# Macaron block: routed-LoRA half feed-forwards around rotary sliding-window grouped-query attention

A Trainium2 kernel in Tile, and a series of changes to it. Each change is traced through the code, then its result is given.

The kernel runs two halves of four 128-token tiles through a half-weighted feed-forward with a top-2 routed LoRA, then causal attention over a 128-key window, then the feed-forward again. The query and key projections and most of the value and output projections are Strassen-Winograd products: seven block products per matrix product, with operand sums on GpSimd or VectorE and recombination by PSUM accumulation and VectorE additions. Attention goes through 32 units (half, key group, batch); each unit packs 4 heads by 32 queries into 128 partitions, and `scores` of the next unit are issued while the present one is finished. PSUM has two tags of four banks, `mm` for products and `s` for scores, transposes and the product with `ar_sb`; most temporaries and raw weights have one slot. Semaphores are generated from the tile accesses, and `tc.manual_schedule` keeps the named engines in written order.

## The inputs

The reference program's inputs, by name, type and shape:

~~~text
L0_attn_x: float32 [4, 256, 512]
L0_attn_wq: float32 [512, 4096]
L0_attn_wk: float32 [512, 1024]
L0_attn_wv: float32 [512, 1024]
L0_attn_wo: float32 [4096, 512]
L0_ffn_W_base: float32 [512, 512]
L0_ffn_b_base: float32 [512]
L0_ffn_W_router: float32 [8, 512]
L0_ffn_lora_A: float32 [8, 16, 512]
L0_ffn_lora_B: float32 [8, 512, 16]
~~~

## The kernel

This version passes the check below.

~~~python
from collections import deque
from contextlib import ExitStack
import numpy as np
import concourse.bass as bass
import concourse.tile as tile
from concourse import mybir
from concourse.bass import ts
from concourse.masks import make_identity
from concourse._compat import with_exitstack
F32 = mybir.dt.float32
AF = mybir.ActivationFunctionType
ALU = mybir.AluOpType
AX = mybir.AxisListType
P = 128
B, S, D = 4, 256, 512
T = B * S
NT = T // P
NH, NKV, HD = 32, 8, 128
G = NH // NKV
E, R = 8, 16
KC = D // P
NHALF = 2
TH = T // NHALF
TPH = NT // NHALF
BPH = B // NHALF
BLK = 32
NB = P // BLK
EPS = 1e-5
SCALING = 32.0 / 16.0
SM_SCALE = HD ** -0.5
NEG = -3.0e38
@with_exitstack
def macaron_kernel(
    ctx: ExitStack,
    tc: tile.TileContext,
    x: bass.AP,
    wq: bass.AP,
    wk: bass.AP,
    wv: bass.AP,
    wo: bass.AP,
    w_base: bass.AP,
    b_base: bass.AP,
    w_ar: bass.AP,
    w_b: bass.AP,
    cos: bass.AP,
    sin: bass.AP,
    out: bass.AP,
):
    nc = tc.nc
    const = ctx.enter_context(tc.tile_pool(name="const", bufs=1))
    sb = ctx.enter_context(tc.tile_pool(name="sb", bufs=2))
    ps = ctx.enter_context(tc.tile_pool(name="ps", bufs=2, space=bass.MemoryType.PSUM))
    def mm_bank(name):
        return ps.tile([P, 512], F32, tag="mm", bufs=4, name=name)
    def score_bank(name):
        return ps.tile([P, 512], F32, tag="s", bufs=4, name=name)
    xt = [const.tile([P, D], F32, tag=f"x{t}", name=f"x{t}") for t in range(NT)]
    def load_x(*ts_):
        for t in ts_:
            nc.sync.dma_start(out=xt[t], in_=x[ts(t, P), :])
    load_x(0, 1)
    ar_sb = const.tile([P, KC, E * R + E], F32, name="ar_sb")
    nc.sync.dma_start(out=ar_sb, in_=w_ar.rearrange("(c p) f -> p c f", p=P))
    load_x(2, 3)
    wb_sb = const.tile([P, KC, D], F32, name="wb_sb")
    nc.sync.dma_start(out=wb_sb, in_=w_base.rearrange("(c p) f -> p c f", p=P))
    half_bias = const.tile([P, D], F32, name="half_bias")
    nc.sync.dma_start(out=half_bias, in_=b_base.partition_broadcast(P))
    load_x(4, 5, 6, 7)
    lb_sb = const.tile([E * R, D], F32, name="lb_sb")
    nc.sync.dma_start(out=lb_sb, in_=w_b)
    cos_sb = const.tile([HD, S], F32, name="cos_sb")
    nc.sync.dma_start(out=cos_sb, in_=cos[:, :S])
    sin_sb = const.tile([HD, S], F32, name="sin_sb")
    nc.sync.dma_start(out=sin_sb, in_=sin[:, :S])
    weights = {}
    def load_k(h, g):
        wk_g = sb.tile([P, KC, 2 * HD], F32, tag="wk", bufs=1, name=f"wk_{h}_{g}")
        nc.sync.dma_start(
            out=wk_g, in_=wk[:, ts(g // 2, 2 * HD)].rearrange("(c p) f -> p c f", p=P)
        )
        weights["k", h, g] = wk_g
    def load_q(h, g):
        wq_g = sb.tile([P, KC, G * HD], F32, tag="wq", bufs=1, name=f"wq_{h}_{g}")
        nc.sync.dma_start(out=wq_g, in_=wq[:, ts(g, G * HD)].rearrange("(c p) f -> p c f", p=P))
        weights["q", h, g] = wq_g
    def load_v(h, g):
        wv_g = sb.tile([P, KC, 2 * HD], F32, tag="wv", bufs=1, name=f"wv_{h}_{g}")
        nc.sync.dma_start(
            out=wv_g, in_=wv[:, ts(g // 2, 2 * HD)].rearrange("(c p) f -> p c f", p=P)
        )
        weights["v", h, g] = wv_g
    def sums_a(a11, a12, a21, a22, s1, s2, s4):
        for dst, p, q, op in (
            (s1, a21, a22, ALU.add), (s2, s1, a11, ALU.subtract),
            (s4, a12, s2, ALU.subtract), (a21, a11, a21, ALU.subtract),
        ):
            nc.gpsimd.tensor_tensor(dst, p, q, op)
        return a11, a12, s4, a22, s1, s2, a21
    def sums_b(b11, b12, b21, b22, t1, t2, t3, t4):
        for dst, p, q in ((t3, b22, b12), (t1, b12, b11), (t2, b22, t1), (t4, b21, t2)):
            nc.gpsimd.tensor_tensor(dst, p, q, ALU.subtract)
        return b11, b21, b22, t4, t1, t2, t3
    def sum_weights(kind, h, g):
        w = weights[kind, h, g]
        n = w.shape[-1] // 2
        new = sb.tile([P, 3, 2, n], F32, tag=f"w{kind}s", bufs=1, name=f"w{kind}s_{h}_{g}")
        weights[kind + "s", h, g] = sums_a(
            w[:, :2, :n], w[:, 2:, :n], w[:, :2, n:], w[:, 2:, n:], *(new[:, i] for i in range(3))
        )
    def load_o(h, g):
        wo_g = sb.tile([P, G, D], F32, tag="wo", name=f"wo_{h}_{g}")
        nc.sync.dma_start(out=wo_g, in_=wo[ts(g, G * HD), :].rearrange("(c p) f -> p c f", p=P))
        weights["o", h, g] = wo_g
    def sum_o_weights(h, g):
        w = weights["o", h, g]
        new = sb.tile([P, 3, 2, D // 2], F32, tag="wos", bufs=1, name=f"wos_{h}_{g}")
        t1 = w[:, :2, D // 2 :]
        if (h, g) == groups[-1]:
            t1 = sb.tile([P, 3, 2, D // 2], F32, tag="wqs", bufs=1, name=f"wot_{h}_{g}")[:, 0]
        weights["os", h, g] = sums_b(
            w[:, :2, : D // 2], w[:, :2, D // 2 :], w[:, 2:, : D // 2], w[:, 2:, D // 2 :],
            t1, *(new[:, i] for i in range(3)),
        )
    eps = const.tile([P, 1], F32, name="eps")
    nc.gpsimd.memset(eps, EPS)
    root = const.tile([P, 1], F32, name="root")
    nc.scalar.activation(root, eps, AF.Sqrt)
    ident = const.tile([P, P], F32, name="ident")
    make_identity(nc, ident)
    idle = ps.tile([P, KC, P], F32, tag="s", bufs=4, name="idle")
    for n in range(21):
        nc.tensor.transpose(idle[:, n % KC, :], ident, ident)
    def by_heads(dst, make):
        make(dst, 0)
        other = sb.tile(list(dst.shape), F32, tag="by_heads", bufs=1, name=f"{dst.name}_hi")
        for j in range(1, G):
            make(other, j * BLK)
            nc.gpsimd.tensor_copy(dst[ts(j, BLK), :], other[ts(j, BLK), :])
    def fill_mask(dst, row):
        nc.gpsimd.memset(dst, 0.0)
        nc.gpsimd.affine_select(
            out=dst, in_=dst, compare_op=ALU.is_ge,
            fill=NEG, base=P - BLK - row, pattern=[[-1, P]], channel_multiplier=1,
        )
    mask = const.tile([P, P], F32, name="mask")
    by_heads(mask, fill_mask)
    def fill_pick(dst, row):
        nc.gpsimd.memset(dst, 1.0)
        nc.gpsimd.affine_select(
            out=dst, in_=dst, compare_op=ALU.is_ge,
            fill=0.0, base=P - BLK - row, pattern=[[-1, P + BLK]], channel_multiplier=1,
        )
    pick = const.tile([P, P + BLK], F32, name="pick")
    by_heads(pick, fill_pick)
    def picked(p):
        n = (2 * p + 2) * BLK
        w = pick[:, P - BLK - 2 * p * BLK :][:, :n].bitcast(mybir.dt.int32).unsqueeze(1)
        return bass.AP(tensor=w.tensor, offset=w.offset, ap=[w.ap[0], [-BLK, 2], w.ap[2]])
    probs = const.tile([P, 2 * NB, P], F32, name="probs")
    for e in range(NB - 1):
        nc.gpsimd.memset(probs[:, e, (e + 1) * BLK :], 0.0)
    old = const.tile([P, NB, BLK], F32, name="old")
    nc.gpsimd.memset(old, 1.0)
    nc.gpsimd.affine_select(
        out=old, in_=old, compare_op=ALU.is_gt,
        fill=0.0, base=0, pattern=[[-BLK, NB], [-1, BLK]], channel_multiplier=1,
    )
    new = const.tile([P, NB, BLK], F32, name="new")
    nc.gpsimd.tensor_scalar(new, old, -1.0, 1.0, ALU.mult, ALU.add)
    rank = const.tile([P, E], F32, name="rank")
    for e in range(E):
        nc.gpsimd.memset(rank[:, e : e + 1], float(E - e))
    nc.gpsimd.tensor_scalar(half_bias, half_bias, 0.5, None, ALU.mult)
    moments = {}
    def measure(t, tag):
        stats = sb.tile([P, nc.vector.BN_STATS_DIM], F32, tag="stats", bufs=4, name=f"st_{tag}_{t}")
        nc.vector.bn_stats(stats, xt[t])
        mv = sb.tile([P, nc.vector.BN_AGGR_DIM], F32, tag="mv", bufs=4, name=f"mv_{tag}_{t}")
        nc.vector.bn_aggr(mv, stats)
        std = sb.tile([P, 1], F32, tag="std", bufs=4, name=f"sd_{tag}_{t}")
        nc.scalar.activation(std, mv[:, 1:2], AF.Sqrt, bias=eps)
        moments[tag, t] = mv, std
    def scale(t, tag):
        if (tag, t) not in moments:
            measure(t, tag)
        mv, std = moments[tag, t]
        rstd = sb.tile([P, 1], F32, tag="rstd", bufs=4, name=f"rs_{tag}_{t}")
        nc.vector.reciprocal(rstd, std)
        xc = sb.tile([P, D], F32, tag="xc", bufs=3, name=f"xc_{tag}_{t}")
        if tag == "f1":
            shift = sb.tile([P, 1], F32, tag="shift", bufs=4, name=f"sh_{tag}_{t}")
            nc.vector.scalar_tensor_tensor(shift, mv[:, 0:1], -1.0, rstd, ALU.mult, ALU.mult)
            nc.scalar.activation(xc, xt[t], AF.Identity, bias=shift, scale=rstd)
        else:
            nc.vector.tensor_scalar(xc, xt[t], mv[:, 0:1], rstd, ALU.subtract, ALU.mult)
        moments[tag, t] = xc
    def norm(t, xn, i, tag, scaled=False):
        if not scaled:
            scale(t, tag)
        xc = moments[tag, t]
        pt = ps.tile([P, KC, P], F32, tag="s", bufs=4, name=f"pt_{tag}_{t}")
        for c in range(KC):
            nc.tensor.transpose(pt[:, c, :], xc[:, ts(c, P)], ident)
        nc.scalar.copy(xn[:, :, ts(i, P)], pt)
    def route(t0, n_tiles, hl, tag):
        def small(n, name):
            return sb.tile([P, n_tiles, n], F32, tag=name, bufs=1, name=f"{name}_{tag}_{t0}")
        def wide(a):
            return a.to_broadcast([P, n_tiles, E])
        logits = hl[:, :, E * R :]
        rk = rank.unsqueeze(1).to_broadcast([P, n_tiles, E])
        m1, m2, r1, r2 = (small(1, n) for n in ("m1", "m2", "r1", "r2"))
        l1, k1, s1, l2, k2, s2, pe = (small(E, n) for n in ("l1", "k1", "s1", "l2", "k2", "s2", "pe"))
        den = small(1, "den")
        v = nc.vector
        v.tensor_reduce(m1, logits, AX.X, ALU.max)
        v.tensor_tensor(l1, logits, wide(m1), ALU.subtract)
        nc.scalar.activation(pe, l1, AF.Exp)
        v.scalar_tensor_tensor(k1, l1, 0.0, rk, ALU.is_equal, ALU.mult)
        v.tensor_reduce(r1, k1, AX.X, ALU.max)
        v.tensor_tensor(s1, k1, wide(r1), ALU.is_equal)
        v.scalar_tensor_tensor(l2, s1, NEG, l1, ALU.mult, ALU.add)
        v.tensor_reduce(m2, l2, AX.X, ALU.max)
        v.tensor_tensor(k2, l2, wide(m2), ALU.is_equal)
        v.tensor_tensor(k2, k2, rk, ALU.mult)
        v.tensor_reduce(r2, k2, AX.X, ALU.max)
        v.tensor_tensor(s2, k2, wide(r2), ALU.is_equal)
        v.tensor_tensor(s1, s1, s2, ALU.add)
        v.tensor_tensor(pe, pe, s1, ALU.mult)
        v.tensor_reduce(den, pe, AX.X, ALU.add)
        v.reciprocal(den, den)
        v.scalar_tensor_tensor(pe, pe, SCALING, wide(den), ALU.mult, ALU.mult)
        for i in range(n_tiles):
            ha = hl[:, i, : E * R].rearrange("p (e r) -> p e r", e=E)
            nc.gpsimd.tensor_tensor(ha, ha, pe[:, i, :].unsqueeze(2).to_broadcast([P, E, R]), ALU.mult)
    def ffn(tiles, tag, then):
        n, t0 = len(tiles), tiles[0]
        xf, po, state = {}, {}, {}
        def x_of(i, c):
            return xf[i // 2][:, c, ts(i % 2, P)]
        def enter(i, scaled=False):
            if i % 2 == 0:
                xf[i // 2] = sb.tile(
                    [P, KC, 2 * P], F32, tag="oT", bufs=4, name=f"xn_{tag}_{tiles[i]}"
                )
            norm(tiles[i], xf[i // 2], i % 2, tag, scaled)
        def look(i):
            measure(tiles[i], tag)
        def shape(i):
            scale(tiles[i], tag)
        def turn(i):
            enter(i, scaled=True)
        def narrow(i):
            t = tiles[i]
            if i == 0:
                state["hl"] = sb.tile([P, TPH, E * R + E], F32, tag="hl", name=f"hl_{tag}_{t0}")[:, :n, :]
            pa = score_bank(f"pa_{tag}_{t}")
            for c in range(KC):
                nc.tensor.matmul(
                    pa[:, : E * R + E], x_of(i, c), ar_sb[:, c, :],
                    start=(c == 0), stop=(c == KC - 1),
                )
            nc.scalar.copy(state["hl"][:, i, :], pa[:, : E * R + E])
            nc.gpsimd.tensor_tensor(xt[t], xt[t], half_bias, ALU.add)
        def shares():
            route(t0, n, state["hl"], tag)
        def base(i, chunks=range(KC)):
            if chunks[0] == 0:
                po[i] = mm_bank(f"po_{tag}_{tiles[i]}")
            for c in chunks:
                nc.tensor.matmul(po[i], x_of(i, c), wb_sb[:, c, :], start=(c == 0), stop=False)
        def gated():
            hl = state["hl"]
            pt = ps.tile([P, n, P], F32, tag="s", bufs=4, name=f"ph_{tag}_{t0}")
            for i in range(n):
                nc.tensor.transpose(pt[:, i, :], hl[:, i, : E * R], ident)
            state["ht"] = sb.tile([P, TPH, P], F32, tag="ht", bufs=1, name=f"ht_{tag}_{t0}")
            nc.scalar.copy(state["ht"][:, :n, :], pt)
        def leave(i):
            out, t = po.pop(i), tiles[i]
            nc.tensor.matmul(out, state["ht"][:, i, :], lb_sb, start=False, stop=True)
            nc.vector.scalar_tensor_tensor(xt[t], out, 0.5, xt[t], ALU.mult, ALU.add)
            then(t)
        steps = {
            "M": look, "X": shape, "T": turn, "N": enter, "A": narrow, "R": shares, "G": gated,
            "B": base, "H": lambda i: base(i, range(KC // 2)), "K": lambda i: base(i, range(KC // 2, KC)),
            "L": leave,
        }
        return lambda s: steps[s[0]](*(int(i) for i in s[1:]))
    qT, kT, vS, xs, z, total = {}, {}, {}, {}, {}, {}
    def rope(dst, src, name, view=lambda t: t, later=None):
        a = sb.tile([HD, TH], F32, tag="ra", name=f"ra_{name}")
        b = sb.tile([HD, TH], F32, tag="rb", name=f"rb_{name}")
        half, n = HD // 2, TH // S
        def twice(t):
            return t.rearrange("p (n s) -> p n s", n=n)
        def angle(t):
            return t.unsqueeze(1).to_broadcast([t.shape[0], n, S])
        nc.vector.tensor_tensor(twice(a), twice(src), angle(cos_sb), ALU.mult)
        for o, i in ((0, half), (half, 0)):
            nc.vector.tensor_tensor(
                twice(b[o : o + half, :]), twice(src[i : i + half, :]),
                angle(sin_sb[o : o + half, :]), ALU.mult,
            )
        def close():
            nc.gpsimd.tensor_tensor(dst, view(a), view(b), ALU.add)
        close() if later is None else later.append(close)
    def sum_tokens(h, *engines):
        sums = sb.tile([P, 4, 2, S], F32, tag="xs", bufs=1, name=f"xs_{h}")
        (b11, b12), (b21, b22) = ((xa[h][:, c : c + 2, :S], xa[h][:, c : c + 2, S:]) for c in (0, 2))
        t1, t2, t3, t4 = (sums[:, i] for i in range(4))
        xs[h] = (b11, b21, b22, t4, t1, t2, t3)
        return {
            n: lambda engine=engine, ops=ops: engine.tensor_tensor(*ops, ALU.subtract)
            for n, engine, ops in zip(
                range(1, 5), engines,
                ((t1, b12, b11), (t2, b22, t1), (t3, b22, b12), (t4, b21, t2)),
            )
        }
    def add(dst, bank, other):
        nc.vector.tensor_tensor(dst, bank, other, ALU.add)
    def temp(name, at):
        return sb.tile([HD, TH], F32, tag=name, bufs=1, name=f"{name}_{at}")
    def queries(h, g, copy, later=None):
        state = {}
        qT[h, g] = sb.tile([HD, BPH, S // BLK, G, BLK], F32, tag="qT", name=f"qT_{h}_{g}")
        def product(n, bank=None):
            w, x = weights["qs", h, g][n - 1], xs[h][n - 1]
            new = bank is None
            if new:
                bank = mm_bank(f"q{n}_{h}_{g}")
            for j in range(2):
                for c in range(2):
                    nc.tensor.matmul(
                        bank[:, ts(j, S)], w[:, c, ts(j, HD)], x[:, c, :],
                        start=(new and j == 0 and c == 0), stop=(c == 1), skip_group_check=True,
                    )
            return bank
        def turn(b, j, src, later=None):
            rope(
                qT[h, g][:, b, :, j : j + 2, :], src, f"q_{h}_{g}_{b}_{j}",
                lambda t: t.rearrange("p (j e q) -> p e j q", j=2, q=BLK), later,
            )
        def first():
            state["p1"] = product(1)
            state["p1c"] = temp("p1c", f"q_{h}_{g}")
            copy(state["p1c"], state["p1"])
        def sixth():
            state["p6"], state["u2"] = product(6), temp("u2", f"q_{h}_{g}")
            add(state["u2"], state["p6"], state["p1c"])
        def seventh():
            state["p7"], state["v1"] = product(7), temp("v1", f"q_{h}_{g}")
            add(state["v1"], state["p7"], state["u2"])
        def fifth():
            state["p5"] = product(5)
            add(state["p6"], state["p5"], state["v1"])
            turn(1, 2, state["p6"])
        def second():
            turn(0, 0, product(2, state["p1"]))
        def fourth():
            bank = product(4, state["p7"])
            add(bank, bank, state["u2"])
            turn(0, 2, bank)
        def third():
            product(3, state["p5"])
            add(state["p5"], state["p5"], state["u2"])
            turn(1, 0, state["p5"], later)
        return {"1": first, "2": second, "3": third, "4": fourth, "5": fifth, "6": sixth, "7": seventh}
    def keys(h, g):
        x, w = xs[h], weights["ks", h, g]
        banks = [mm_bank(f"k{n}_{h}_{g}").rearrange("p (b s) -> p b s", b=BPH) for n in range(2)]
        (c11, c12), (c21, c22) = ((bank[:, 0, :], bank[:, 1, :]) for bank in banks)
        p1c, u2, v1 = (temp(n, f"k_{h}_{g}")[:, :S] for n in ("p1c", "u2", "v1"))
        def product(n, dst, start=False):
            for c in range(2):
                nc.tensor.matmul(
                    dst, w[n - 1][:, c, :], x[n - 1][:, c, :],
                    start=(start and c == 0), stop=(c == 1), skip_group_check=True,
                )
        for i in range(2):
            kT[h, g + i] = sb.tile([HD, TH], F32, tag="kT", bufs=3, name=f"kT_{h}_{g + i}")
        def first():
            product(1, c11, True)
            nc.scalar.copy(p1c, c11)
            product(6, c22, True)
        def both():
            add(u2, c22, p1c)
        def second():
            product(5, c12)
            add(v1, c12, u2)
            product(7, c21)
            add(c22, c21, v1)
        def others():
            product(2, c11)
            product(4, c21)
            add(c21, c21, u2)
            rope(kT[h, g + 1], banks[1].rearrange("p b s -> p (b s)"), f"k_{h}_{g + 1}")
            product(3, c12)
            add(c12, c12, u2)
            rope(kT[h, g], banks[0].rearrange("p b s -> p (b s)"), f"k_{h}_{g}")
        return first, both, second, others
    def project_values(h, g):
        x, w = xs[h], weights["vs", h, g]
        dst = sb.tile([P, TPH, 2 * HD], F32, tag="v", name=f"v_{h}_{g}")
        vS[h, g] = dst
        banks = [mm_bank(f"v{n}_{h}_{g}").rearrange("p (b i f) -> p b i f", b=BPH, i=2) for n in range(2)]
        (c11, c12), (c21, c22) = ((bank[:, 0], bank[:, 1]) for bank in banks)
        (v11, v12), (v21, v22) = (
            (dst[:, :2, cols], dst[:, 2:, cols]) for cols in (slice(0, HD), slice(HD, 2 * HD))
        )
        p1c, u2, v1 = (
            temp(n, f"v_{h}_{g}")[:, :S].rearrange("p (i f) -> p i f", i=2) for n in ("p1c", "u2", "v1")
        )
        def product(n, bank, start=False):
            for i in range(2):
                for c in range(2):
                    nc.tensor.matmul(
                        bank[:, i, :], x[n - 1][:, c, ts(i, P)], w[n - 1][:, c, :],
                        start=(start and i == 0 and c == 0), stop=(c == 1), skip_group_check=True,
                    )
        def first():
            product(1, c11, True)
            nc.scalar.copy(p1c, c11)
            product(6, c22, True)
        def both():
            add(u2, c22, p1c)
        def second():
            product(5, c12)
            add(v1, c12, u2)
            product(7, c21)
            add(v22, c21, v1)
        def others():
            product(2, c11)
            product(4, c21)
            add(v21, c21, u2)
            product(3, c12)
            nc.scalar.copy(v11, c11)
            add(v12, c12, u2)
        return first, both, second, others
    def project_v(h, g, i):
        if i == 0:
            vS[h, g] = sb.tile([P, TPH, 2 * HD], F32, tag="v", name=f"v_{h}_{g}")
        pv = mm_bank(f"pv_{h}_{g}_{i}")
        for c in range(KC):
            nc.tensor.matmul(
                pv[:, : 2 * HD], xa[h][:, c, ts(i, P)], weights["v", h, g][:, c, :],
                start=(c == 0), stop=(c == KC - 1),
            )
        nc.scalar.copy(vS[h, g][:, i, :], pv[:, : 2 * HD])
    def scores(h, g, b):
        o = b * S
        q, k = qT[h, g][:, b], kT[h, g]
        pr = probs
        mx = sb.tile([P, 2 * NB], F32, tag="mx", bufs=3, name=f"mx_{h}_{g}_{b}")
        sm = sb.tile([P, 2 * NB], F32, tag="sm", bufs=3, name=f"sm_{h}_{g}_{b}")
        pa = score_bank(f"sa_{h}_{g}_{b}").rearrange("p (c k) -> p c k", k=P)
        for e in range(NB):
            n = (e + 1) * BLK
            nc.tensor.matmul(pa[:, e, :n], q[:, e], k[:, o : o + n], start=True, stop=True)
        for e in range(NB):
            n = (e + 1) * BLK
            nc.vector.tensor_tensor_reduce(
                pr[:, e, :n], pa[:, e, :n], mask[:, P - n :], SM_SCALE, -3.4e38,
                ALU.add, ALU.max, mx[:, e : e + 1],
            )
        pairs = []
        for p in range(NB // 2):
            pb = score_bank(f"sb_{h}_{g}_{b}_{p}")
            for r in range(2):
                m = 2 * p + r
                at = r * P + m * BLK
                nc.tensor.matmul(
                    pb[:, at : at + P + BLK], q[:, NB + m],
                    k[:, o + m * BLK : o + m * BLK + P + BLK], start=True, stop=True,
                )
            w = picked(p)
            n = w.shape[-1]
            pb = pb.rearrange("p (r k) -> p r k", k=P)
            nc.vector.copy_predicated(pb[:, :2, :n], w, pb[:, 1:3, :n])
            pb = pb[:, :2, :]
            nc.vector.tensor_reduce(mx[:, NB + 2 * p : NB + 2 * p + 2], pb, AX.X, ALU.max)
            pairs.append(pb)
        return pr, mx, sm, pairs, f"{h}_{g}_{b}"
    def exponentials(pr, mx, sm, pairs, name):
        nm = sb.tile([P, 2 * NB], F32, tag="nm", bufs=3, name=f"nm_{name}")
        nc.vector.tensor_scalar(nm[:, :NB], mx[:, :NB], -1.0, None, ALU.mult)
        nc.vector.tensor_scalar(nm[:, NB:], mx[:, NB:], -SM_SCALE, None, ALU.mult)
        for n in range(2 * NB):
            keys_of = min(n + 1, NB) * BLK
            src, scale = (
                (pr[:, n, :], 1.0) if n < NB else (pairs[(n - NB) // 2][:, n % 2, :], SM_SCALE)
            )
            nc.scalar.activation(
                pr[:, n, :keys_of], src[:, :keys_of], AF.Exp, bias=nm[:, n : n + 1], scale=scale,
                accum_out=sm[:, n : n + 1],
            )
    def normalize(pr, sm):
        nc.vector.reciprocal(sm, sm)
        for n in range(0, 2 * NB, NB):
            w = pr[:, n : n + NB, :]
            nc.gpsimd.tensor_tensor(
                w, w, sm[:, n : n + NB].unsqueeze(2).to_broadcast([P, NB, P]), ALU.mult
            )
    def transposes(h, g, b, pr):
        def turn(n0, name):
            pt = ps.tile([P, NB, G, BLK], F32, tag="s", bufs=4, name=f"{name}_{h}_{g}_{b}")
            for e in range(NB):
                nc.tensor.transpose(pt[:, e, :, :], pr[:, n0 + e, :], ident)
            return pt
        p0 = sb.tile([P, NB, G, BLK], F32, tag="p0", bufs=1, name=f"p0_{h}_{g}_{b}")
        nc.scalar.copy(p0, turn(0, "t0"))
        pt = turn(NB, "t1")
        parts = []
        for n, w in enumerate((old, new)):
            part = sb.tile([P, NB, G, BLK], F32, tag=f"p1{n}", bufs=1, name=f"p1{n}_{h}_{g}_{b}")
            nc.vector.tensor_tensor(
                part, pt, w.unsqueeze(2).to_broadcast([P, NB, G, BLK]), ALU.mult
            )
            parts.append(part)
        return p0, parts
    def values(h, g, b, p0, p1):
        oT = sb.tile([HD, G, S], F32, tag="oT", bufs=4, name=f"oT_{h}_{g}_{b}")
        v = vS[h, g - g % 2]
        cols = ts(g % 2, HD)
        for i, parts in enumerate(([p0], p1)):
            po = mm_bank(f"o{'ab'[i]}_{h}_{g}_{b}")
            for n, part in enumerate(parts):
                nc.tensor.matmul(
                    po, v[:, 2 * b + n, cols], part, start=(n == 0), stop=(n == len(parts) - 1)
                )
            nc.scalar.copy(
                oT[:, :, ts(i, P)].rearrange("p j (e q) -> p e j q", e=NB),
                po.rearrange("p (e j q) -> p e j q", e=NB, j=G),
            )
        return oT
    def outputs(h, g, b, oT):
        t = h * TPH + 2 * b
        new = sb.tile([HD, 3, 2, P], F32, tag="oTs", name=f"oTs_{h}_{g}_{b}")
        lhs = sums_a(
            oT[:, :2, :P], oT[:, 2:, :P], oT[:, :2, P:], oT[:, 2:, P:], *(new[:, i] for i in range(3))
        )
        if g == 0:
            for n in (16, 75):
                z[n, b] = sb.tile([P, D], F32, tag=f"z{n}", name=f"z{n}_{h}_{b}")
        def product(which, dst):
            py = mm_bank(f"y_{h}_{g}_{b}_{which[0]}")
            for i, n in enumerate(which):
                for c in range(2):
                    nc.tensor.matmul(
                        py[:, ts(i, D // 2)], lhs[n - 1][:, c, :], weights["os", h, g][n - 1][:, c, :],
                        start=(i == 0 and c == 0), stop=(c == 1), skip_group_check=True,
                    )
            if g == 0 and dst in (16, 75):
                nc.scalar.copy(z[dst, b], py)
            elif dst in (16, 75):
                end = (h, g + (b == BPH - 1)) == groups[-1] or (g == NKV - 1)
                nc.vector.tensor_tensor(py if end else z[dst, b], py, z[dst, b], ALU.add)
                if end:
                    total[dst, b] = py
                    if dst == 16:
                        nc.scalar.copy(z[dst, b], py)
            else:
                dst = xt[t + dst][:, : len(which) * D // 2]
                nc.vector.tensor_tensor(dst, py[:, : len(which) * D // 2], dst, ALU.add)
        return [
            lambda which=which, dst=dst: product(which, dst)
            for which, dst in (((4,), 1), ((1, 6), 16), ((2, 3), 0), ((7, 5), 75))
        ]
    def add_sums(h, b):
        t = h * TPH + 2 * b
        s16, s75, z16 = total[16, b], total[75, b], z[16, b]
        x0, x1 = xt[t], xt[t + 1]
        lo, hi = slice(0, D // 2), slice(D // 2, D)
        for dst, other in (
            (s16[:, hi], z16[:, lo]), (x0, s16), (s75[:, lo], z16[:, lo]), (s75[:, lo], z16[:, hi]),
            (x0[:, hi], s75[:, hi]), (x1, s75), (x1[:, hi], s75[:, lo]),
        ):
            nc.vector.tensor_tensor(dst, other, dst, ALU.add)
    def out_project(h, g, b, i, oT):
        t = h * TPH + 2 * b + i
        py = mm_bank(f"y_{g}_{t}")
        for j in range(G):
            nc.tensor.matmul(
                py, oT[:, j, ts(i, P)], weights["o", h, g][:, j, :], start=(j == 0), stop=(j == G - 1)
            )
        nc.vector.tensor_tensor(xt[t], py, xt[t], ALU.add)
    groups = [(h, g) for h in range(NHALF) for g in range(NKV)]
    units = [(h, g, b) for h, g in groups for b in range(BPH)]
    load_k(*groups[0])
    load_q(*groups[0])
    load_v(*groups[0])
    load_o(*groups[0])
    xa = [None] * NHALF
    def norm_attn(t, scaled=False):
        h, i = divmod(t, TPH)
        if i == 0:
            xa[h] = sb.tile([P, KC, TH], F32, tag="xa", name=f"xa_{h}")
        norm(t, xa[h], i, "a", scaled)
    def store(t):
        nc.sync.dma_start(out=out[ts(t, P), :], in_=xt[t])
    def tiles(h, b0, n):
        t0 = h * TPH + 2 * b0
        return list(range(t0, t0 + 2 * n))
    behind = deque()
    def norm_later(t):
        if t >= TPH:
            behind.append(t)
        measure(t, "a")
    halves = [ffn(tiles(h, 0, BPH), "f1", norm_later) for h in range(NHALF)]
    ctx.enter_context(
        tc.manual_schedule(engines={mybir.EngineType.Pool, mybir.EngineType.Activation})
    )
    in_order = ctx.enter_context(ExitStack())
    in_order.enter_context(
        tc.manual_schedule(engines={mybir.EngineType.PE, mybir.EngineType.DVE})
    )
    def attn(step):
        t = int(step[1:])
        if step[0] == "X":
            scale(t, "a")
        else:
            norm_attn(t, scaled=True)
    for h, order in (
        (0, "M0 M1 X0 X1 T0 T1 M2 A0 X2 M3 A1 T2 X3 B0 T3 A2 A3"), (1, "M0 M1 X0 X1"), (0, "B1"),
        (1, "T0 T1 M2 M3 X2"), (0, "R B2"), (1, "X3 T2"), (0, "B3"), (1, "T3"), (0, "G"),
        (1, "A0 A1 A2 A3"), (0, "L0 L1"), (1, "R"), (0, "L2 L3"), (None, "X0 X1 X2"), (1, "B0 B1 B2"),
        (None, "T0 T1 X3"), (1, "G"), (None, "T2 T3"),
    ):
        for step in order.split():
            (attn if h is None else halves[h])(step)
    tokens = sum_tokens(0, *(nc.vector,) * 4)
    for step in (1, 2, 3, 4):
        tokens[step]()
    sum_weights("k", *groups[0])
    sum_weights("q", *groups[0])
    for step in "L0 L1 B3".split():
        halves[1](step)
    first, both, second, others = keys(*groups[0])
    ends = []
    steps = queries(*groups[0], nc.scalar.copy, ends)
    first()
    both()
    for step in "L2 L3".split():
        halves[1](step)
    steps["1"]()
    second()
    others()
    load_k(*groups[2])
    for step in ("6", "7", "2", 0, "4", "5", 1, "3"):
        project_v(0, 0, step) if step in (0, 1) else steps[step]()
        if step == "4":
            load_q(*groups[1])
    sum_weights("q", *groups[1])
    ends.pop()()
    load_o(*groups[1])
    late, slow = deque(), {}
    def run(queue, n):
        for _ in range(min(n, len(queue))):
            queue.popleft()()
    loose = {
        9: ("", "", "", "", "0M0 0M1 1M0 1M1"), 5: ("", "", "", "", "0X0 0X1"), 4: ("0T0 0T1", "0A0 0A1", "", "0R"),
        3: ("0B0", "0B1", "0G 1X0 1X1"), 2: ("0L0 0L1 1T0 1T1", "1A0 1A1", "", "1R"),
        1: ("1B0 1B1", "", "1G 1L0 1L1"),
    }
    def fill(left, place):
        for step in (*loose.get(left, ()), "", "", "", "", "")[place].split():
            slow[int(step[0])](step[1:])
    last = units[-1]
    ahead = scores(*units[0])
    exponentials(*ahead)
    for u, (h, g, b) in enumerate(units):
        n = groups.index((h, g)) + 1
        left = len(units) - u
        if left == 3:
            in_order.close()
        if left < 4:
            normalize(ahead[0], ahead[2])
        fill(left, 0)
        parts = []
        def turn(at=(h, g, b), pr=ahead[0]):
            parts.extend(transposes(*at, pr))
        if b == 0 and n < len(groups):
            order = {0: "1n6kv2754t3w", 4: "1yn6a27cy5d4yte3yw"}.get(len(late), "1yyyynyw62754t3")
            steps = queries(*groups[n], nc.scalar.copy if len(late) == 5 else nc.vector.tensor_copy, ends)
            steps |= {
                "y": lambda: run(late, 1), "n": lambda: normalize(ahead[0], ahead[2]),
                "w": lambda: sum_o_weights(h, g), "v": lambda: project_v(0, 0, 2),
                "k": lambda: sum_weights("k", *groups[2]), "a": lambda: fill(left, 1),
                "t": turn, "c": None, "d": None, "e": None,
            }
            if g == NKV - 2 and h + 1 < NHALF:
                more_tokens = sum_tokens(h + 1, *(nc.gpsimd, nc.vector) * 2)
                steps |= {"c": more_tokens[3], "d": more_tokens[1], "e": more_tokens[2]}
            for step in order:
                if steps[step]:
                    steps[step]()
            ends.pop()()
        elif b == 1 and n + 1 < len(groups):
            both, second, others = begun
            both()
            run(late, 1)
            if g == NKV - 2 and h + 1 < NHALF:
                more_tokens[4]()
            second()
            normalize(ahead[0], ahead[2])
            if n % 2 == 1:
                sum_weights("v", *groups[n + 1])
            others()
            fill(left, 4)
            turned = [behind.popleft() for _ in range(2 if behind and n % 2 == 0 else 0)]
            for t in turned:
                scale(t, "a")
            if n % 2 == 0 and n + 2 < len(groups):
                sum_weights("k", *groups[n + 2])
            if n % 2 == 1 and n + 3 < len(groups):
                load_k(*groups[n + 3])
            elif n % 2 == 0 and n + 2 < len(groups):
                load_v(*groups[n + 2])
            run(late, len(late) - 1)
            for t in turned:
                norm_attn(t, scaled=True)
        else:
            run(late, len(late))
            fill(left, 1)
        if b == 1 and n + 1 < len(groups):
            sum_weights("q", *groups[n + 1])
        if b == 0 and n + 1 < len(groups):
            load_q(*groups[n + 1])
        if b == 0 and 1 < n < len(groups):
            load_o(*groups[n])
        if not parts:
            turn()
        fill(left, 2)
        run(late, len(late) - 1)
        if left > 1:
            ahead = scores(*units[u + 1])
        combine = late.popleft() if g == NKV - 1 and b == 1 and left > 1 else None
        run(late, len(late))
        if (h, g) == groups[-1] and b == 0:
            sum_o_weights(h, g)
        if u == 0:
            project_v(0, 0, 3)
            load_v(*groups[2])
        oT = values(h, g, b, *parts)
        if b == 0 and n + 1 < len(groups):
            first, *begun = keys(*groups[n + 1]) if n % 2 == 1 else project_values(*groups[n])
            first()
        if left > 1:
            exponentials(*ahead)
            if left == 2:
                nc.scalar.activation(root, eps, AF.Sqrt)
            if combine:
                combine()
            late.extend(outputs(h, g, b, oT))
        fill(left, 3)
        if (h, g) == groups[-1]:
            if b == 0:
                late.append(lambda: add_sums(h, 0))
        elif g == NKV - 1:
            late.append(lambda h=h, b=b: add_sums(h, b))
            slow[b] = ffn(tiles(h, b, 1), "f2", store)
        elif (h, g) == groups[-2] and b == BPH - 1:
            late.append(lambda h=h, b=b: add_sums(h, b))
    f2 = [ffn(tiles(last[0], b, 1), "f2", store) for b in range(BPH)]
    for n, order in (
        (0, "N0 N1"), (None, 0), (None, 1), (0, "A0 A1 R B0"), (1, "N0"), (0, "B1"),
        (1, "N1 A0 A1 R"), (0, "G L0 L1"), (1, "B0 G H1 L0 K1 L1"),
    ):
        if n is None:
            out_project(*last, order, oT)
        else:
            for step in order.split():
                f2[n](step)
def kernel(**inputs):
    import concourse.bacc as _bacc
    import concourse.tile as _tile
    from concourse import mybir as _mybir
    from concourse.bass_utils import run_bass_kernel_spmd as _run
    a = {n: np.asarray(v) for n, v in inputs.items()}
    lora_a = a["L0_ffn_lora_A"].reshape(E * R, D)
    half = HD // 2
    freq = np.float32(10000.0) ** (-np.arange(half, dtype=np.float32) / np.float32(half))
    ang = freq[:, None] * np.arange(S, dtype=np.float32)[None, :]
    cos = np.tile(np.cos(ang), (2, TH // S))
    sin = np.tile(np.concatenate([-np.sin(ang), np.sin(ang)]), (1, TH // S))
    host = {
        "x": a["L0_attn_x"].reshape(T, D),
        "wq": a["L0_attn_wq"],
        "wk": a["L0_attn_wk"],
        "wv": a["L0_attn_wv"],
        "wo": a["L0_attn_wo"],
        "w_base": a["L0_ffn_W_base"].T,
        "b_base": a["L0_ffn_b_base"],
        "w_ar": np.concatenate([lora_a, a["L0_ffn_W_router"]]).T,
        "w_b": a["L0_ffn_lora_B"].transpose(0, 2, 1).reshape(E * R, D),
        "cos": cos.astype(np.float32),
        "sin": sin.astype(np.float32),
    }
    nc = _bacc.Bacc("TRN2", target_bir_lowering=False, num_devices=1)
    arrays, args = {}, []
    for name, v in host.items():
        v = np.ascontiguousarray(v)
        arrays[f"in_{name}_dram"] = v
        args.append(
            nc.dram_tensor(f"in_{name}_dram", v.shape, _mybir.dt.from_np(v.dtype), kind="ExternalInput").ap()
        )
    args.append(nc.dram_tensor("out_0_dram", (T, D), F32, kind="ExternalOutput").ap())
    with _tile.TileContext(nc) as tc:
        macaron_kernel(tc, *args)
    r = _run(nc, [arrays], core_ids=[0])
    return r.results[0]["out_0_dram"].reshape(B, S, D)
~~~

## The check

Each version is built for the chip and then run in the instruction-level simulator with its race detector on. The run must end, and the outputs must be finite and agree with the reference within bounds. A version can fail by a data race (a PSUM bank conflict among them), a semaphore race, a deadlock, NaN or inf, wrong values, a read of memory that it has not written, or a refusal by the build. The simulator fills memory that was never written with NaN and refuses most reads of bytes that still belong to an earlier tile. Tile gives a tile its slot at its first write; tiles of one tag take their slots in the order in which the code first writes them, while other ready work may be reordered; a deadlock over slots is found when the kernel is built.

## Change 1, to the kernel above

~~~diff
--- before.py
+++ after.py
@@ -129,19 +129,18 @@
     ident = const.tile([P, P], F32, name="ident")
     make_identity(nc, ident)
     idle = ps.tile([P, KC, P], F32, tag="s", bufs=4, name="idle")
-    for n in range(21):
+    for n in range(16):
         nc.tensor.transpose(idle[:, n % KC, :], ident, ident)
     def by_heads(dst, make):
         make(dst, 0)
-        other = sb.tile(list(dst.shape), F32, tag="by_heads", bufs=1, name=f"{dst.name}_hi")
-        for j in range(1, G):
-            make(other, j * BLK)
-            nc.gpsimd.tensor_copy(dst[ts(j, BLK), :], other[ts(j, BLK), :])
-    def fill_mask(dst, row):
+        other = sb.tile([P, P], F32, tag="by_heads", bufs=1, name=f"{dst.name}_hi")
+        make(other, -BLK)
+        nc.gpsimd.tensor_copy(dst[BLK:, :], other[BLK:, :])
+    def fill_mask(dst, base):
         nc.gpsimd.memset(dst, 0.0)
         nc.gpsimd.affine_select(
             out=dst, in_=dst, compare_op=ALU.is_ge,
-            fill=NEG, base=P - BLK - row, pattern=[[-1, P]], channel_multiplier=1,
+            fill=NEG, base=base + BLK, pattern=[[-1, P]], channel_multiplier=1,
         )
     mask = const.tile([P, P], F32, name="mask")
     by_heads(mask, fill_mask)
~~~

The change drops the idle transposes from 21 to 16, gives `by_heads` one `[P, P]` buffer and one copy of rows `BLK` onward, and recasts `fill_mask` around `base`. Two things are to be checked: whether `mask[:, P - n :]` in `scores` admits for each row exactly the keys up to its position, and whether `by_heads` builds `pick` with a buffer and argument that suit `fill_pick`.

`scores` reads `mask[:, P - n :]` with `n = (e + 1) * BLK`, so key c is mask column c + 96 - 32e. Query i of head j must see keys up to 32e + i, which is mask column 96 + i. `make(dst, 0)` now keeps columns up to 32 + i in rows 0 to 31, 64 short; `make(other, -BLK)` keeps columns up to 32j + i, right only for j = 3. Those are wrong values, which only a run would meet.

`fill_pick` still spans `P + BLK` = 160 columns and still takes its argument as `row`, while `other` has 128 columns. That call, `by_heads(pick, fill_pick)`, is traced after `by_heads(mask, fill_mask)`.

In the mask call, `nc.gpsimd.tensor_copy(dst[BLK:, :], other[BLK:, :])` names partitions 32 to 127, which is 96 partitions from start 32. An engine operand that starts at partition 32 may cover at most 32. The build refuses this copy before it reaches `pick`.

Verdict: the build refuses it.

Result: the version was refused by the build.

~~~text
AssertionError: TensorCopy input 0 (mask_118_hi_123) accesses 96 partitions starting at partition 32; an SBUF/PSUM operand of a non-DMA instruction must start at partition 0 (up to 128 partitions), 64 (up to 64) or 32 or 96 (up to 32)
  line 809, in kernel: macaron_kernel(tc, *args)
  line 146, in macaron_kernel: by_heads(mask, fill_mask)
  line 138, in by_heads: nc.gpsimd.tensor_copy(dst[BLK:, :], other[BLK:, :])
~~~

## Change 2, to the kernel above

~~~diff
--- before.py
+++ after.py
@@ -90,13 +90,13 @@
             out=wv_g, in_=wv[:, ts(g // 2, 2 * HD)].rearrange("(c p) f -> p c f", p=P)
         )
         weights["v", h, g] = wv_g
-    def sums_a(a11, a12, a21, a22, s1, s2, s4):
+    def sums_a(a11, a12, a21, a22, s2, s3, s4):
         for dst, p, q, op in (
-            (s1, a21, a22, ALU.add), (s2, s1, a11, ALU.subtract),
-            (s4, a12, s2, ALU.subtract), (a21, a11, a21, ALU.subtract),
+            (s3, a11, a21, ALU.subtract), (a21, a21, a22, ALU.add),
+            (s2, a21, a11, ALU.subtract), (s4, a12, s2, ALU.subtract),
         ):
             nc.gpsimd.tensor_tensor(dst, p, q, op)
-        return a11, a12, s4, a22, s1, s2, a21
+        return a11, a12, s4, a22, a21, s2, s3
     def sums_b(b11, b12, b21, b22, t1, t2, t3, t4):
         for dst, p, q in ((t3, b22, b12), (t1, b12, b11), (t2, b22, t1), (t4, b21, t2)):
             nc.gpsimd.tensor_tensor(dst, p, q, ALU.subtract)
@@ -623,36 +623,37 @@
             norm_attn(t, scaled=True)
     for h, order in (
         (0, "M0 M1 X0 X1 T0 T1 M2 A0 X2 M3 A1 T2 X3 B0 T3 A2 A3"), (1, "M0 M1 X0 X1"), (0, "B1"),
-        (1, "T0 T1 M2 M3 X2"), (0, "R B2"), (1, "X3 T2"), (0, "B3"), (1, "T3"), (0, "G"),
-        (1, "A0 A1 A2 A3"), (0, "L0 L1"), (1, "R"), (0, "L2 L3"), (None, "X0 X1 X2"), (1, "B0 B1 B2"),
-        (None, "T0 T1 X3"), (1, "G"), (None, "T2 T3"),
+        (1, "T0 T1 M2 M3 X2"), (0, "R B2"), (1, "X3 T2 T3"), (0, "B3 G"), (1, "A0 A1 A2 A3"),
+        (0, "L0 L1 L2 L3"), (None, "X0 X1 X2"), (1, "B0"), (None, "T0 T1 X3"), (1, "R B1"),
+        (None, "T2 T3"), (1, "B2 B3 G"),
     ):
         for step in order.split():
             (attn if h is None else halves[h])(step)
     tokens = sum_tokens(0, *(nc.vector,) * 4)
     for step in (1, 2, 3, 4):
         tokens[step]()
+    for step in "L0 L1 L2 L3".split():
+        halves[1](step)
     sum_weights("k", *groups[0])
     sum_weights("q", *groups[0])
-    for step in "L0 L1 B3".split():
-        halves[1](step)
     first, both, second, others = keys(*groups[0])
     ends = []
     steps = queries(*groups[0], nc.scalar.copy, ends)
     first()
     both()
-    for step in "L2 L3".split():
-        halves[1](step)
     steps["1"]()
     second()
     others()
+    steps["6"]()
     load_k(*groups[2])
-    for step in ("6", "7", "2", 0, "4", "5", 1, "3"):
-        project_v(0, 0, step) if step in (0, 1) else steps[step]()
-        if step == "4":
-            load_q(*groups[1])
+    for step in "27453":
+        steps[step]()
+        if step == "5":
+            project_v(0, 0, 0)
+    load_q(*groups[1])
     sum_weights("q", *groups[1])
     ends.pop()()
+    project_v(0, 0, 1)
     load_o(*groups[1])
     late, slow = deque(), {}
     def run(queue, n):
@@ -681,7 +682,7 @@
         def turn(at=(h, g, b), pr=ahead[0]):
             parts.extend(transposes(*at, pr))
         if b == 0 and n < len(groups):
-            order = {0: "1n6kv2754t3w", 4: "1yn6a27cy5d4yte3yw"}.get(len(late), "1yyyynyw62754t3")
+            order = {0: "1nv2k6754t3w", 4: "1yn6a27cy5d4yte3yw"}.get(len(late), "1yyyynyw62754t3")
             steps = queries(*groups[n], nc.scalar.copy if len(late) == 5 else nc.vector.tensor_copy, ends)
             steps |= {
                 "y": lambda: run(late, 1), "n": lambda: normalize(ahead[0], ahead[2]),
~~~

The change makes `sums_a` keep its first sum in `a21` and the difference in `s3`, and reorders the startup steps and some query products. Two things are to be checked: whether every operation in `sums_a` reads `a21` with the value it needs and the returned order fits the products, and whether the `mm` banks and `p1c`, `u2`, `v1` are free when the new order writes them.

The first tuple of `sums_a` forms `s3` while `a21` is still the raw block. The second overwrites `a21` with `a21 + a22`, the third takes `s2` from that sum minus `a11`, and the fourth takes `s4` from `a12` and `s2`. All run on `nc.gpsimd` in this order. The return has the sum fifth, `s2` sixth and the difference seventh, facing `t1`, `t2`, `t3`, so products 5, 6 and 7 keep their factors.

`mm` has 4 slots. `L0 L1 L2 L3` of `halves[0]` read its four `po` banks before `B0` of `halves[1]` takes one. `L0 L1 L2 L3` of `halves[1]` read its four `po` banks before `first` takes two. `steps["1"]` takes a third and `steps["6"]` the fourth, after `others` has finished with both key banks. Step 2 then ends the bank of product 1, ahead of 7 and 5.

The single slots follow too: `both` reads the key `p1c` before `steps["1"]`, `others` reads the key `u2` before `steps["6"]`, and `second` reads the key `v1` before step 7. In `"1nv2k6754t3w"` step 1 copies its product before step 2 adds to that bank.

Verdict: it passes the check.

Result: the version passed the check.

## Change 3, on top of change 2

~~~diff
--- before.py
+++ after.py
@@ -133,34 +133,33 @@
         nc.tensor.transpose(idle[:, n % KC, :], ident, ident)
     def by_heads(dst, make):
         make(dst, 0)
-        other = sb.tile(list(dst.shape), F32, tag="by_heads", bufs=1, name=f"{dst.name}_hi")
-        for j in range(1, G):
-            make(other, j * BLK)
-            nc.gpsimd.tensor_copy(dst[ts(j, BLK), :], other[ts(j, BLK), :])
-    def fill_mask(dst, row):
+        other = sb.tile([P, P], F32, tag="by_heads", bufs=1, name=f"{dst.name}_hi")
+        make(other, -BLK)
+        nc.gpsimd.tensor_copy(dst[BLK:, :], other[BLK:, :])
+    def fill_mask(dst, base):
         nc.gpsimd.memset(dst, 0.0)
         nc.gpsimd.affine_select(
             out=dst, in_=dst, compare_op=ALU.is_ge,
-            fill=NEG, base=P - BLK - row, pattern=[[-1, P]], channel_multiplier=1,
+            fill=NEG, base=base + BLK, pattern=[[-1, P]], channel_multiplier=1,
         )
     mask = const.tile([P, P], F32, name="mask")
     by_heads(mask, fill_mask)
-    def fill_pick(dst, row):
+    def fill_pick(dst, base):
         nc.gpsimd.memset(dst, 1.0)
         nc.gpsimd.affine_select(
-            out=dst, in_=dst, compare_op=ALU.is_ge,
-            fill=0.0, base=P - BLK - row, pattern=[[-1, P + BLK]], channel_multiplier=1,
-        )
-    pick = const.tile([P, P + BLK], F32, name="pick")
+            out=dst[:, :BLK], in_=dst[:, :BLK], compare_op=ALU.is_ge,
+            fill=0.0, base=base, pattern=[[-1, BLK]], channel_multiplier=1,
+        )
+        nc.gpsimd.affine_select(
+            out=dst[:, BLK:], in_=dst[:, BLK:], compare_op=ALU.is_gt,
+            fill=0.0, base=-base, pattern=[[1, BLK]], channel_multiplier=-1,
+        )
+    pick = const.tile([P, P], F32, name="pick")
     by_heads(pick, fill_pick)
-    def picked(p):
-        n = (2 * p + 2) * BLK
-        w = pick[:, P - BLK - 2 * p * BLK :][:, :n].bitcast(mybir.dt.int32).unsqueeze(1)
-        return bass.AP(tensor=w.tensor, offset=w.offset, ap=[w.ap[0], [-BLK, 2], w.ap[2]])
-    probs = const.tile([P, 2 * NB, P], F32, name="probs")
-    for e in range(NB - 1):
-        nc.gpsimd.memset(probs[:, e, (e + 1) * BLK :], 0.0)
-    old = const.tile([P, NB, BLK], F32, name="old")
+    probs = const.tile([P, 2 * G, P], F32, name="probs")
+    nc.gpsimd.memset(probs[:, :G:2, BLK:], 0.0)
+    picked = pick.bitcast(mybir.dt.int32).rearrange("p (c k) -> p c k", k=BLK)
+    old = const.tile([P, 2, BLK], F32, name="old")
     nc.gpsimd.memset(old, 1.0)
     nc.gpsimd.affine_select(
         out=old, in_=old, compare_op=ALU.is_gt,
@@ -623,37 +622,35 @@
             norm_attn(t, scaled=True)
     for h, order in (
         (0, "M0 M1 X0 X1 T0 T1 M2 A0 X2 M3 A1 T2 X3 B0 T3 A2 A3"), (1, "M0 M1 X0 X1"), (0, "B1"),
-        (1, "T0 T1 M2 M3 X2"), (0, "R B2"), (1, "X3 T2 T3"), (0, "B3 G"), (1, "A0 A1 A2 A3"),
-        (0, "L0 L1 L2 L3"), (None, "X0 X1 X2"), (1, "B0"), (None, "T0 T1 X3"), (1, "R B1"),
-        (None, "T2 T3"), (1, "B2 B3 G"),
+        (1, "T0 T1 M2 M3 X2"), (0, "R B2"), (1, "X3 T2"), (0, "B3"), (1, "T3"), (0, "G"),
+        (1, "A0 A1 A2 A3"), (0, "L0 L1"), (1, "R"), (0, "L2 L3"), (None, "X0 X1 X2"), (1, "B0 B1"),
+        (None, "T0 T1 X3"), (1, "B2"), (None, "T2 T3"),
     ):
         for step in order.split():
             (attn if h is None else halves[h])(step)
     tokens = sum_tokens(0, *(nc.vector,) * 4)
     for step in (1, 2, 3, 4):
         tokens[step]()
-    for step in "L0 L1 L2 L3".split():
-        halves[1](step)
     sum_weights("k", *groups[0])
     sum_weights("q", *groups[0])
+    for step in "G L0 L1 B3".split():
+        halves[1](step)
     first, both, second, others = keys(*groups[0])
     ends = []
     steps = queries(*groups[0], nc.scalar.copy, ends)
     first()
     both()
+    for step in "L2 L3".split():
+        halves[1](step)
     steps["1"]()
     second()
     others()
-    steps["6"]()
     load_k(*groups[2])
-    for step in "27453":
-        steps[step]()
-        if step == "5":
-            project_v(0, 0, 0)
+    for step in ("6", "7", "2", 0, "4", 1, "5", "3"):
+        project_v(0, 0, step) if step in (0, 1) else steps[step]()
     load_q(*groups[1])
     sum_weights("q", *groups[1])
     ends.pop()()
-    project_v(0, 0, 1)
     load_o(*groups[1])
     late, slow = deque(), {}
     def run(queue, n):
~~~

The change rebuilds `mask`, `pick`, `probs` and `old` for two query blocks, makes `picked` a view, and reorders the startup steps. Two things are to be checked: whether these constants have the shapes, contents and call form that `scores`, `new` and `transposes` use, and whether the `mm` banks held by `halves[1]` leave slots for `keys` and `queries` in the new order.

`scores` calls `picked(p)`, but `picked` is now a view. `old` has the shape `[P, 2, BLK]` while its `affine_select` runs a pattern of `NB` = 4 by 32. `probs[:, :G:2, BLK:]` zeroes chunks 0 and 2 only, leaving columns 64 to 127 of chunk 1 unwritten for `normalize`. All of these stand after `by_heads(mask, fill_mask)`.

For `mm`, `halves[1]` holds three banks after `B2`. `L0 L1` free two and `B3` takes one, so two are held when `first` takes two for the keys, 4 in all. `L2 L3` free two before `steps["1"]` takes a bank, so the startup order fits the four slots.

The mask call runs `make(dst, 0)`, then `make(other, -BLK)`, then `nc.gpsimd.tensor_copy(dst[BLK:, :], other[BLK:, :])`. Both operands start at partition 32 and cover 128 - 32 = 96 partitions. From a start of 32 an engine operand may cover no more than 32. The build refuses this copy while `mask` is being made, ahead of the faults named above.

Verdict: the build refuses it.

Result: the version was refused by the build.

~~~text
AssertionError: TensorCopy input 0 (mask_123_hi_128) accesses 96 partitions starting at partition 32; an SBUF/PSUM operand of a non-DMA instruction must start at partition 0 (up to 128 partitions), 64 (up to 64) or 32 or 96 (up to 32)
  line 808, in kernel: macaron_kernel(tc, *args)
  line 146, in macaron_kernel: by_heads(mask, fill_mask)
  line 138, in by_heads: nc.gpsimd.tensor_copy(dst[BLK:, :], other[BLK:, :])
~~~

## Change 4, on top of change 2

~~~diff
--- before.py
+++ after.py
@@ -623,37 +623,35 @@
             norm_attn(t, scaled=True)
     for h, order in (
         (0, "M0 M1 X0 X1 T0 T1 M2 A0 X2 M3 A1 T2 X3 B0 T3 A2 A3"), (1, "M0 M1 X0 X1"), (0, "B1"),
-        (1, "T0 T1 M2 M3 X2"), (0, "R B2"), (1, "X3 T2 T3"), (0, "B3 G"), (1, "A0 A1 A2 A3"),
-        (0, "L0 L1 L2 L3"), (None, "X0 X1 X2"), (1, "B0"), (None, "T0 T1 X3"), (1, "R B1"),
-        (None, "T2 T3"), (1, "B2 B3 G"),
+        (1, "T0 T1 M2 M3 X2"), (0, "R B2"), (1, "X3 T2"), (0, "B3"), (1, "T3"), (0, "G"),
+        (1, "A0 A1 A2 A3"), (0, "L0 L1"), (1, "R"), (0, "L2 L3"), (None, "X0 X1 X2"), (1, "B0 B1"),
+        (None, "T0 T1 X3"), (1, "B2"), (None, "T2 T3"),
     ):
         for step in order.split():
             (attn if h is None else halves[h])(step)
     tokens = sum_tokens(0, *(nc.vector,) * 4)
     for step in (1, 2, 3, 4):
         tokens[step]()
-    for step in "L0 L1 L2 L3".split():
-        halves[1](step)
     sum_weights("k", *groups[0])
     sum_weights("q", *groups[0])
+    for step in "G L0 L1 B3".split():
+        halves[1](step)
     first, both, second, others = keys(*groups[0])
     ends = []
     steps = queries(*groups[0], nc.scalar.copy, ends)
     first()
     both()
+    for step in "L2 L3".split():
+        halves[1](step)
     steps["1"]()
     second()
     others()
-    steps["6"]()
     load_k(*groups[2])
-    for step in "27453":
-        steps[step]()
-        if step == "5":
-            project_v(0, 0, 0)
+    for step in ("6", "7", "2", 0, "4", 1, "5", "3"):
+        project_v(0, 0, step) if step in (0, 1) else steps[step]()
     load_q(*groups[1])
     sum_weights("q", *groups[1])
     ends.pop()()
-    project_v(0, 0, 1)
     load_o(*groups[1])
     late, slow = deque(), {}
     def run(queue, n):
~~~

The change reorders startup so that the last steps of `halves[1]` interleave with the first `keys` and `queries`, and moves the `project_v` calls among the query products. Two things are to be checked: whether four `mm` banks suffice for the `po`, key, query and `pv` tiles in that order, and whether `G` of `halves[1]` follows its `R` and precedes every `L`.

`mm` has 4 slots. `halves[0]` gives back its four with `L0` to `L3`, and then `B0 B1` and `B2` of `halves[1]` take three. `L0 L1` return two and `B3` takes one, so two `po` banks are held. `first` adds two key banks, which makes 4. `L2 L3` stand before `steps["1"]`, so the first query bank is the third one held.

`others` ends both key banks before steps 6 and 7 take banks, and step 2 ends the bank of product 1 before the first `pv`. Step 4 ends the bank of product 7, and step 5 finds free slots beside product 6. The single slots agree: `both` reads the key `p1c` before `steps["1"]`, and `others` reads the key `u2` before step 6.

`R` of `halves[1]` stands between `L0 L1` and `L2 L3` of `halves[0]`, after `A0 A1 A2 A3`. The later `"G L0 L1 B3"` transposes the scaled `hl` into `ht` before any `L` of `halves[1]`, and the one `ht` slot was last read by `L3` of `halves[0]`.

Verdict: it passes the check.

Result: the version passed the check.

## Change 5, on top of change 2

~~~diff
--- before.py
+++ after.py
@@ -129,7 +129,7 @@
     ident = const.tile([P, P], F32, name="ident")
     make_identity(nc, ident)
     idle = ps.tile([P, KC, P], F32, tag="s", bufs=4, name="idle")
-    for n in range(21):
+    for n in range(16):
         nc.tensor.transpose(idle[:, n % KC, :], ident, ident)
     def by_heads(dst, make):
         make(dst, 0)
@@ -382,9 +382,8 @@
             kT[h, g + i] = sb.tile([HD, TH], F32, tag="kT", bufs=3, name=f"kT_{h}_{g + i}")
         def first():
             product(1, c11, True)
-            nc.scalar.copy(p1c, c11)
+            nc.vector.tensor_copy(p1c, c11)
             product(6, c22, True)
-        def both():
             add(u2, c22, p1c)
         def second():
             product(5, c12)
@@ -399,7 +398,7 @@
             product(3, c12)
             add(c12, c12, u2)
             rope(kT[h, g], banks[0].rearrange("p b s -> p (b s)"), f"k_{h}_{g}")
-        return first, both, second, others
+        return first, second, others
     def project_values(h, g):
         x, w = xs[h], weights["vs", h, g]
         dst = sb.tile([P, TPH, 2 * HD], F32, tag="v", name=f"v_{h}_{g}")
@@ -421,9 +420,8 @@
                     )
         def first():
             product(1, c11, True)
-            nc.scalar.copy(p1c, c11)
+            nc.vector.tensor_copy(p1c, c11)
             product(6, c22, True)
-        def both():
             add(u2, c22, p1c)
         def second():
             product(5, c12)
@@ -432,12 +430,12 @@
             add(v22, c21, v1)
         def others():
             product(2, c11)
+            nc.scalar.copy(v11, c11)
             product(4, c21)
             add(v21, c21, u2)
             product(3, c12)
-            nc.scalar.copy(v11, c11)
             add(v12, c12, u2)
-        return first, both, second, others
+        return first, second, others
     def project_v(h, g, i):
         if i == 0:
             vS[h, g] = sb.tile([P, TPH, 2 * HD], F32, tag="v", name=f"v_{h}_{g}")
@@ -604,56 +602,44 @@
         return list(range(t0, t0 + 2 * n))
     behind = deque()
     def norm_later(t):
+        behind.append(t)
         if t >= TPH:
-            behind.append(t)
-        measure(t, "a")
+            measure(t, "a")
+        elif len(behind) > 1:
+            norm_attn(behind.popleft())
     halves = [ffn(tiles(h, 0, BPH), "f1", norm_later) for h in range(NHALF)]
-    ctx.enter_context(
-        tc.manual_schedule(engines={mybir.EngineType.Pool, mybir.EngineType.Activation})
-    )
-    in_order = ctx.enter_context(ExitStack())
-    in_order.enter_context(
-        tc.manual_schedule(engines={mybir.EngineType.PE, mybir.EngineType.DVE})
-    )
-    def attn(step):
-        t = int(step[1:])
-        if step[0] == "X":
-            scale(t, "a")
-        else:
-            norm_attn(t, scaled=True)
+    ctx.enter_context(tc.manual_schedule(engines={mybir.EngineType.Pool}))
+    with tc.manual_schedule(engines={
+        mybir.EngineType.PE, mybir.EngineType.DVE, mybir.EngineType.Activation
+    }):
+        for step in "M0 M1 X0 X1 T0 T1 M2 A0 X2 M3 A1 T2 X3 B0 T3 A2 B1 A3".split():
+            halves[0](step)
     for h, order in (
-        (0, "M0 M1 X0 X1 T0 T1 M2 A0 X2 M3 A1 T2 X3 B0 T3 A2 A3"), (1, "M0 M1 X0 X1"), (0, "B1"),
-        (1, "T0 T1 M2 M3 X2"), (0, "R B2"), (1, "X3 T2 T3"), (0, "B3 G"), (1, "A0 A1 A2 A3"),
-        (0, "L0 L1 L2 L3"), (None, "X0 X1 X2"), (1, "B0"), (None, "T0 T1 X3"), (1, "R B1"),
-        (None, "T2 T3"), (1, "B2 B3 G"),
+        (0, "R B2"), (1, "N0 N1"), (0, "B3 G"), (1, "A0"),
+        (0, "L0 L1"), (1, "A1 B0"), (0, "L2 L3"), (1, "N2 N3 A2 B1 A3 R"),
+        (None, ""), (1, "B2 B3 G L0 L1 L2 L3"),
     ):
+        if h is None:
+            norm_attn(behind.popleft())
+            tokens = sum_tokens(0, *(nc.vector,) * 4)
+            for step in (1, 2, 3, 4):
+                tokens[step]()
         for step in order.split():
-            (attn if h is None else halves[h])(step)
-    tokens = sum_tokens(0, *(nc.vector,) * 4)
-    for step in (1, 2, 3, 4):
-        tokens[step]()
-    for step in "L0 L1 L2 L3".split():
-        halves[1](step)
+            halves[h](step)
     sum_weights("k", *groups[0])
     sum_weights("q", *groups[0])
-    first, both, second, others = keys(*groups[0])
+    for step in keys(*groups[0]):
+        step()
+    load_k(*groups[2])
     ends = []
     steps = queries(*groups[0], nc.scalar.copy, ends)
-    first()
-    both()
-    steps["1"]()
-    second()
-    others()
-    steps["6"]()
-    load_k(*groups[2])
-    for step in "27453":
+    for step in "1627543":
         steps[step]()
-        if step == "5":
-            project_v(0, 0, 0)
     load_q(*groups[1])
     sum_weights("q", *groups[1])
     ends.pop()()
-    project_v(0, 0, 1)
+    for i in range(2):
+        project_v(0, 0, i)
     load_o(*groups[1])
     late, slow = deque(), {}
     def run(queue, n):
@@ -668,6 +654,13 @@
         for step in (*loose.get(left, ()), "", "", "", "", "")[place].split():
             slow[int(step[0])](step[1:])
     last = units[-1]
+    ctx.enter_context(
+        tc.manual_schedule(engines={mybir.EngineType.Pool, mybir.EngineType.Activation})
+    )
+    in_order = ctx.enter_context(ExitStack())
+    in_order.enter_context(
+        tc.manual_schedule(engines={mybir.EngineType.PE, mybir.EngineType.DVE})
+    )
     ahead = scores(*units[0])
     exponentials(*ahead)
     for u, (h, g, b) in enumerate(units):
@@ -698,21 +691,24 @@
                     steps[step]()
             ends.pop()()
         elif b == 1 and n + 1 < len(groups):
-            both, second, others = begun
-            both()
+            if n % 2 == 1:
+                first, second, others = keys(*groups[n + 1])
+            else:
+                first, second, others = project_values(*groups[n])
+            first()
             run(late, 1)
             if g == NKV - 2 and h + 1 < NHALF:
                 more_tokens[4]()
             second()
             normalize(ahead[0], ahead[2])
-            if n % 2 == 1:
-                sum_weights("v", *groups[n + 1])
             others()
             fill(left, 4)
             turned = [behind.popleft() for _ in range(2 if behind and n % 2 == 0 else 0)]
             for t in turned:
                 scale(t, "a")
-            if n % 2 == 0 and n + 2 < len(groups):
+            if n % 2 == 1:
+                sum_weights("v", *groups[n + 1])
+            elif n + 2 < len(groups):
                 sum_weights("k", *groups[n + 2])
             if n % 2 == 1 and n + 3 < len(groups):
                 load_k(*groups[n + 3])
@@ -744,9 +740,6 @@
             project_v(0, 0, 3)
             load_v(*groups[2])
         oT = values(h, g, b, *parts)
-        if b == 0 and n + 1 < len(groups):
-            first, *begun = keys(*groups[n + 1]) if n % 2 == 1 else project_values(*groups[n])
-            first()
         if left > 1:
             exponentials(*ahead)
             if left == 2:
~~~

The change folds `both` into `first`, starts `keys` and `project_values` in the `b == 1` branch, and leaves most of startup outside manual order except on Pool. Two things are to be checked: whether `xs`, `vs` and `u2` are written before the moved products and additions read them, and whether the startup tiles on `mm`, `xc` and `p1c` get slots without a cycle under the freer schedule.

`norm_later` normalizes tiles 0, 1 and 2 within `L1`, `L2` and `L3`; the `None` entry does tile 3 and then makes the four sums, ahead of `keys(*groups[0])`. For the second half, `c`, `d` and `e` write three sums at `b == 0`, and `more_tokens[4]()` writes `t4` before `others` multiplies by it. `sum_weights("v", *groups[n + 1])` at odd `n` precedes `project_values(*groups[n])` at the next even `n`. `first` itself writes `u2`, which `second` reads.

Slots of a tag go in code order, so a circle needs a holder whose last use stands after the request. On `mm`, `L0 L1` of `halves[0]` precede `B0` of `halves[1]`, and `L2 L3` precede its `B1`. All four `L` of `halves[1]` precede the keys, and the key steps end before `"1627543"`, where 2 closes a bank before 7.

`xc` has 3 slots and, in code order, at most two tiles open, as after `X0 X1`; without `scaled=True`, `norm` scales and transposes in one call. The key `p1c` is last read in `first`, before query step 1. Each of these startup waits points backwards, so none closes a circle.

Verdict: it passes the check.

Result: the version passed the check.
